# A change to a kernel

A Trainium2 kernel in raw Bass. Each change is traced through the code before it is run; then its result is given, and at the end why.

## The inputs

From the reference program:

~~~python
kernel_name = 'mk_xattn_seq_d2_seqx_r4_e37ab4'
~~~

The reference program's inputs, by name, type and shape:

~~~text
x: float32 [32, 128, 512]
ctx_2048: float32 [32, 128, 512]
mask_Bx1xSxS2_ff0: float32 [32, 1, 128, 128]
L0_xattn_w_qk: float32 [128, 128]
L0_xattn_w_v: float32 [128, 128]
L0_xattn_b_v: float32 [128]
L0_xattn_w_t: float32 [128, 128]
L0_xattn_b_t: float32 [128]
L1_xattn_Wq: float32 [512, 512]
L1_xattn_bq: float32 [512]
L1_xattn_Wk: float32 [512, 128]
L1_xattn_bk: float32 [128]
L1_xattn_Wv: float32 [512, 128]
L1_xattn_bv: float32 [128]
L1_xattn_Wo: float32 [512, 512]
L1_xattn_bo: float32 [512]
L1_xattn_gamma: float32 [512]
L1_xattn_beta: float32 [512]
~~~

## The kernel

This version passes the check below. Parts that the changes do not touch are left out, as marked.

~~~python
from contextlib import ExitStack
import numpy as np
import concourse.bass as bass
from concourse import mybir
F32 = mybir.dt.float32
F32R = mybir.dt.float32r
I32 = mybir.dt.int32
ALU = mybir.AluOpType
ACT = mybir.ActivationFunctionType
AX = mybir.AxisListType
P = 128
B = 32
PAIRS = B // 2
N = 512
KC = N // P
KV = 8
G = 4
HD = 16
# ... lines 19 to 22 left out
A0 = P + 2
# ... lines 24 to 69 stand in the diff
        def sb(name, shape, dt=F32):
            return es.enter_context(nc.sbuf_tensor(name, shape, dt))
        def ps(name, shape):
            return es.enter_context(nc.psum_tensor(name, shape, F32))
# ... lines 74 to 80 stand in the diff
        per_n, ln_eps, quarter, minus_half, three_halves = (
            cst[:, c:c + 1].broadcast_to([P, 2]) for c in range(C_LN, C_ALL))
        ident_r = sb("ident_r", [P, P], F32R)
        cols = sb("cols", [P, G + 3])
        bq_raw, bk_s, bv_s, b0_s = cols[:, 0:G], cols[:, G:G + 1], cols[:, G + 1:G + 2], cols[:, G + 2:G + 3]
        gram_h = sb("gram_h", [P, P], F32R)
        gram_l = sb("gram_l", [P, P], F32R)
        cw_h = sb("cw_h", [P, CW], F32R)
        cw_l = sb("cw_l", [P, CW], F32R)
        cb_s = sb("cb_s", [P, X0])
        att = sb("att", [P, 2, KC, N])
        setup = att[:].rearrange("p a b n -> p (a b n)")
        cw_s = setup[:, 4 * N:4 * N + CW]
        wqk_s, wv_s, wt_s, wtT_s = (setup[:, 5 * N + n * P:5 * N + (n + 1) * P] for n in range(4))
# ... lines 95 to 107 left out
        flag_col = sb("flag_col", [P, 2])
        flag_i = sb("flag_i", [1, 1], I32)
        xs = sb("xs", [P, 2, N])
        ys = sb("ys", [P, 2, N])
# ... lines 112 to 116 left out
        zh = sb("zh", [P, 2, N], F32R)
        zl = sb("zl", [P, 2, N], F32R)
        ta = sb("ta", [P, 2, KC, CW])
        negmax = sb("negmax", [P, 2, KC])
# ... lines 121 to 124 left out
        x2 = sb("x2", [P, KC, 2, P])
        x2h = sb("x2h", [P, KC, 2, P], F32R)
        x2l = sb("x2l", [P, KC, 2, P], F32R)
        eth, etl = x2h, x2l
        kh = sb("kh", [P, 2, P], F32R)
        kl = sb("kl", [P, 2, P], F32R)
        kph = sb("kph", [P, 2, 2, P], F32R)
        kpl = sb("kpl", [P, 2, 2, P], F32R)
        qstack = sb("qstack", [P, KV // 2, 2, G, P], F32R)
        kstack = sb("kstack", [P, 2, KV, P], F32R)
        vts = sb("vts", [P, 2, P])
        v2 = sb("v2", [P, 2, KV, 2 * HD])
        qh = sb("qh", [P, 2, G, P], F32R)
        ql = sb("ql", [P, 2, G, P], F32R)
        maxima = sb("maxima", [P, 2, KV // 2, 2, 2 * G])
# ... lines 140 to 145 stand in the diff
        res, outb = late[:, 0], late[:, 1]
        at = sb("at", [P, N])
        ath = sb("ath", [P, G, P], F32R)
        atl = sb("atl", [P, G, P], F32R)
        bns = sb("bns", [P, 2, 6])
# ... lines 151 to 168 stand in the diff
        x_in = es.enter_context(nc.semaphore("x_in"))
        y_in = es.enter_context(nc.semaphore("y_in"))
        mask_in = es.enter_context(nc.semaphore("mask_in"))
        qstack_in = [es.enter_context(nc.semaphore(f"qstack_in{p}")) for p in range(KV // 2)]
        maxrow_in = [es.enter_context(nc.semaphore(f"maxrow_in{p}")) for p in range(KV // 2)]
# ... lines 174 to 183 left out
        setup_pe = es.enter_context(nc.semaphore("setup_pe"))
        setup_dve = es.enter_context(nc.semaphore("setup_dve"))
# ... lines 186 to 191 left out
        wo_ready = es.enter_context(nc.semaphore("wo_ready"))
        mask_sums_done = es.enter_context(nc.semaphore("mask_sums_done"))
        flag_marks = es.enter_context(nc.semaphore("flag_marks"))
# ... lines 195 to 201 stand in the diff
                return
            eng.wait_ge(sem[name], value)
        RELEASE = {}
# ... lines 205 to 211 stand in the diff
                RELEASE[f"tva{j}{k}"] = ("ta_raw", 4 * j + k, 1)
# ... lines 213 to 229 stand in the diff
            _, prev, back = plan[name]
# ... lines 231 to 242 stand in the diff
            def load_x(pair):
                sp.dma_start(xs[:], x[bass.ts(pair, 2)].rearrange("b c n -> c b n")).then_inc(x_in, 16)
# ... lines 245 to 331 left out
            for j in range(2):
# ... lines 333 to 340 stand in the diff
                wait(pool, "tva_ps", i - 1, 4 * j + 3)
                nc.gpsimd.tensor_tensor(xh[:, j], xs[:, j], one_col, ALU.mult).then_inc(sem["xh_done"], 1)
# ... lines 343 to 402 left out
            def newton_root(q):
# ... lines 404 to 409 left out
                half, t, dev, shift = nv[:, 1], nv[:, 4], nv[:, 5], nv[:, 7]
                wait(pool, "ln_guess", q, 0)
                for old, new in ((yi[:].bitcast(F32), nv[:, 2]), (nv[:, 2], nv[:, 3]), (nv[:, 3], nv[:, 6])):
                    link(op(t, old, old, ALU.mult))
                    link(op(dev, t, half, ALU.mult))
# ... lines 415 to 421 stand in the diff
                    split_x(i + 1, 0)
# ... lines 423 to 437 left out
                if s3 and (s1 or s2):
                    scale_shift(i - 2, 1)
# ... lines 440 to 448 stand in the diff
            for j in range(2):
# ... lines 450 to 461 left out
        @block.tensor
# ... lines 463 to 487 stand in the diff
                mm(o[:, 0:X0], a, cw_l[:, 0:X0], start=False, stop=True).then_inc(sem["tva_ps"], 1)
            def energy(i, plan, j, n):
                name = f"en{j}{n}"
                if n == 0:
# ... lines 492 to 498 stand in the diff
                mm(o, b, zh[:, j], start=False, stop=True).then_inc(sem["en_ps"], 1)
            def attend(i, plan, j, h):
                name = f"b{j}{h}"
                if h == 0:
                    wait(pe, "tv_done", i, j)
# ... lines 504 to 510 stand in the diff
            def ctx_transpose(i, plan, j):
                name = f"et{j}"
                if j == 0:
# ... lines 514 to 543 stand in the diff
                    last = mm(o, wq_l[:, k, g], x2h[:, k], start=False, stop=k == KC - 1)
                last.then_inc(sem["q_ps"], 1)
            def residual_transpose(q, plan, i, j):
                name = f"r{j}"
# ... lines 548 to 554 stand in the diff
                if g == 0:
                    wait(pe, "kb_done", q, 0)
                for j in range(2):
                    for p in range(KV // 2):
                        name = f"mx{g}{p}"
# ... lines 560 to 615 stand in the diff
                    last = mm(o, atl[:, g], wo_h[:, g], start=False, stop=g == G - 1)
                last.then_inc(sem["wo_ps"], 1)
            def iteration(i, plan, s0, s1, s2, masked):
# ... lines 619 to 660 left out
                    energy(i, plan, 1, 3)
# ... lines 662 to 669 stand in the diff
                    attend(i, plan, 0, 0)
                    attend(i, plan, 0, 1)
                if s2:
                    for kv in range(4, KV):
                        scores(q, plan, i, 1, kv, masked)
                if s0:
                    z_project(i, plan, 0)
# ... lines 677 to 687 stand in the diff
                    out_project(q, plan, i, 1)
            iteration(-1, START, True, False, False, False)
# ... lines 690 to 697 stand in the diff
            def rest(masked):
                if masked:
# ... lines 700 to 716 left out
        def _(act):
            ident_f, copy_f, exp_f = ACT.Identity, ACT.Copy, ACT.Exp
# ... lines 719 to 756 stand in the diff
                                         ).then_inc(sem["v2_done"], 1)
            def x2_high(i, j):
                wait(act, "x2_done", i, j)
                wait(act, "v_ps", i, 0)
                nc.scalar.activation(x2h[:, :, j], x2[:, :, j], copy_f).then_inc(sem["x2h_done"], 1)
# ... lines 762 to 781 stand in the diff
                nc.scalar.activation(ath[:], at[:].rearrange("p (g l) -> p g l", g=G), copy_f
                                     ).then_inc(sem["ath_done"], 1)
# ... lines 784 to 789 left out
                                     ).then_inc(sem["nrm_done"], 1)
# ... lines 791 to 802 left out
            def iteration(i, plan, s0, s1, s2, s3, setup=False):
# ... lines 804 to 845 left out
                    exp_energy(i, plan, 1, 3)
# ... lines 847 to 857 stand in the diff
                    z_high(i, plan, 0)
                    z_high(i, plan, 1)
                if s1:
# ... lines 861 to 866 left out
# ... lines 867 to 873 stand in the diff
            iteration(2, FULL, True, True, True, True)
            with act.Fori(3, PAIRS - 1) as i:
                iteration(i, FULL, True, True, True, True)
# ... lines 877 to 880 left out
        def _(dve):
            tt, stt, cp = nc.vector.tensor_tensor, nc.vector.scalar_tensor_tensor, nc.vector.tensor_copy
            nc.vector.memset(cw_s[:, ONE:A0], 0.0)
# ... lines 884 to 899 stand in the diff
            tt(cw_l[:], cw_s, cw_h[:].bitcast(F32), ALU.subtract).then_inc(cw_ready, 1)
# ... lines 901 to 916 left out
            def setup_flag_marks():
                dve.wait_ge(mask_sums_done, 2)
# ... lines 919 to 934 stand in the diff
                wait(dve, "tv_done", i - 1, j)
                nc.vector.reciprocal(rowinv[:, j], rowsum[:, j]).then_inc(sem["rowinv_done"], 1)
            def layer0_out(i, plan, j):
# ... lines 938 to 944 stand in the diff
                nc.vector.reciprocal(colinv[:, j], colneg[:, j]).then_inc(sem["colinv_done"], 1)
                wait(dve, "colinv_done", i, j)
                for m in range(KC):
                    stt(ta[:, j, m, A0:A0 + P], att_v[:, m, 0:P], colinv[:, j, m:m + 1], ta[:, j, m, A0:A0 + P],
                        ALU.mult, ALU.add).then_inc(sem["pre_done"], 1)
                wait(dve, "pre_done", i, 4 * j + 3)
                wait(dve, "x2l_done", i - 1, j)
# ... lines 952 to 982 stand in the diff
                wait(dve, "m_ps", q - 1, 0)
# ... lines 984 to 986 left out
                red(high, heads.unsqueeze(3), AX.X, ALU.max).then_inc(sem["mrow_done"], 1)
                wait(dve, "mrow_done", q, 0)
                red(minus_high, high.bitcast(F32).unsqueeze(3), AX.X, ALU.max, negate=True).then_inc(sem["mrow_done"], 1)
                wait(dve, "mrow_done", q, 1)
                with nc.allow_low_precision(reason="two addends whose difference is rounded once, as the low part"):
                    red(low, maxima[:].rearrange("x t p j m -> x (p j) m t"), AX.X, ALU.add).then_inc(sem["mrow_done"], 1)
# ... lines 993 to 1017 stand in the diff
                nc.vector.bn_stats(bns[:, j], res[:, j]).then_inc(sem["bns_done"], 1)
# ... lines 1019 to 1022 left out
            def finish_last_rows():
# ... lines 1024 to 1029 left out
                tt(outb[:, 1], outb[:, 1], gamma_b[:], ALU.mult).then_inc(last_rows, 1)
                dve.wait_ge(last_rows, 2)
# ... lines 1032 to 1039 stand in the diff
                if s2:
# ... lines 1041 to 1073 left out
                if s1:
# ... lines 1075 to 1077 left out
                    energy_max(i, plan, 1, 2)
# ... lines 1079 to 1090 stand in the diff
                if setup:
                    setup_query_weights()
                    setup_flag_marks()
# ... lines 1094 to 1102 stand in the diff
            setup_kv_weights()
            iteration(0, START, FIRST, True, True, False, False, setup=True)
# ... lines 1105 to 1113 left out
def shape_constants():
    c = np.zeros((P, C_ALL), np.float32)
    c[:, C_ID:C_ID + P] = np.eye(P)
# ... lines 1117 to 1126 stand in the diff
            c[pair * MROWS + row, C_GMASK + g] = 1.0
            c[3 * 32 + row, C_MODD + 2 * j + odd] = 1.0
# ... lines 1129 to 1136 left out
    wo = np.asarray(L1_xattn_Wo).reshape(KV, G, HD, N).transpose(1, 0, 2, 3).reshape(N, N)
# ... lines 1138 to 1152 left out
~~~

## The check

Each version is built for the chip and then run in the instruction-level simulator with its race detector on. The run must end, and the outputs must be finite and agree with the reference within bounds. A version can fail by a data race, a semaphore race, a deadlock, NaN or inf, wrong values, a read of memory that it has not written, or a refusal by the build. The simulator fills memory that was never written with NaN and refuses most reads of bytes that still belong to an earlier tile.

## Change 1, to the kernel above

~~~diff
--- before.py
+++ after.py
@@ -24,46 +24,34 @@
 X0 = A0 + P
 CW = X0 + P
 BW = P + 2
+FLAG = N - 4
+SWAP_HALVES = [(lane + HD) % (2 * HD) for lane in range(2 * HD)]
 MROWS = 2 * 2 * G * 2
 C_ID = 0
 C_KVMASK = C_ID + P
 C_ONES = C_KVMASK + KV
-C_GMASK = C_ONES + 2 * 2 * HD
+C_GMASK = C_ONES + 1
 C_ODD = C_GMASK + G
 C_MODD = C_ODD + 2
 C_LN = C_MODD + 4
 LN_CONSTANTS = (1.0 / N, LN_EPS, 0.25, -0.5, 1.5)
 C_ALL = C_LN + len(LN_CONSTANTS)
-GEN_USES = (
-    [(f"q{g}", 2) for g in range(G)]
-    + [("et0", 1), ("et1", 1), ("r0", 2), ("m", 2), ("mpad", 2), ("r1", 2)]
-    + [("k", 1), ("v", 1)]
-    + [("z0", 0), ("z1", 0), ("wo0", 2), ("vt0", 1), ("vt1", 1), ("wo1", 2)]
+GEN_USES = ()
+WIDE_USES = (
+    [("tva00", 1), ("tva01", 1), ("tva02", 1), ("tva03", 1), ("q0", 2), ("q1", 2), ("en00", 1), ("mx00", 2), ("mx01", 2), ("mx02", 2), ("mx03", 2), ("q2", 2), ("en01", 1), ("mx10", 2), ("mx11", 2), ("mx12", 2), ("mx13", 2), ("q3", 2), ("en02", 1), ("tva10", 1), ("tva11", 1), ("mx20", 2), ("mx21", 2), ("mx22", 2), ("mx23", 2), ("tva12", 1), ("tva13", 1), ("et0", 1), ("et1", 1), ("mx30", 2), ("mx31", 2), ("mx32", 2), ("mx33", 2), ("r0", 2), ("en03", 1), ("en10", 1), ("m", 2), ("r1", 2), ("k", 1), ("v", 1), ("en11", 1), ("en12", 1), ("en13", 1), ("st00", 2), ("st01", 2), ("st02", 2), ("st03", 2), ("st04", 2), ("st05", 2), ("st06", 2), ("st07", 2), ("o00", 2), ("o01", 2), ("st10", 2), ("st11", 2), ("st12", 2), ("st13", 2), ("b00", 1), ("b01", 1), ("st14", 2), ("st15", 2), ("st16", 2), ("st17", 2), ("z0", 0), ("z1", 0), ("wo0", 2), ("o10", 2), ("o11", 2), ("vt", 1), ("b10", 1), ("b11", 1), ("wo1", 2)]
 )
-WIDE_USES = (
-    [(f"tva0{k}", 1) for k in range(KC)]
-    + [("en00", 1)] + [(f"mx0{p}", 2) for p in range(4)] + [("en01", 1)] + [(f"mx1{p}", 2) for p in range(4)]
-    + [("en02", 1)] + [("tva10", 1), ("tva11", 1)] + [(f"mx2{p}", 2) for p in range(4)]
-    + [("tva12", 1), ("tva13", 1)] + [(f"mx3{p}", 2) for p in range(4)]
-    + [("en03", 1), ("en10", 1), ("en11", 1), ("en12", 1), ("en13", 1)]
-    + [(f"st0{kv}", 2) for kv in range(8)]
-    + [(f"st1{kv}", 2) for kv in range(4)] + [("b00", 1), ("b01", 1)]
-    + [(f"st1{kv}", 2) for kv in range(4, KV)] + [("b10", 1), ("b11", 1)]
-)
-GEN_SLOTS, WIDE_SLOTS = 2, 4
-def ring(uses, slots, stages, stages_before):
-    now = [n for n, s in uses if s in stages]
-    before = [n for n, s in uses if s in stages_before]
-    assert len(now) % slots == 0 and len(before) % slots == 0
+GEN_SLOTS, WIDE_SLOTS = 0, 8
+def ring(uses, first, slots, stages, past):
+    at, held = past
+    held = {bank: (name, back + 1) for bank, (name, back) in held.items()}
     plan = {}
-    for at, name in enumerate(now):
-        if at >= slots:
-            plan[name] = (at % slots, now[at - slots], 0)
-        elif before:
-            plan[name] = (at % slots, before[len(before) - slots + at], 1)
-        else:
-            plan[name] = (at % slots, None, 0)
-    return plan
+    for name, stage in uses:
+        if stage in stages:
+            bank = first + at
+            plan[name] = (bank, *held.get(bank, (None, 0)))
+            held[bank] = (name, 0)
+            at = (at + 1) % slots
+    return plan, (at, held)
 def build_xattn(nc, x, ctx, mask, w_qk, w_v, w_t, b_t, Wq, Wk, Wv, Wo, bo, gamma, beta, columns, consts, out):
     es = ExitStack()
     with es:
@@ -74,7 +62,7 @@
         cst = sb("cst", [P, C_ALL])
         ident = cst[:, C_ID:C_ID + P]
         kvmask = cst[:, C_KVMASK:C_KVMASK + KV]
-        ones_eo = cst[:, C_ONES:C_ONES + 4 * HD].rearrange("p (o c) -> p o c", o=2)
+        ones = cst[:, C_ONES:C_ONES + 1]
         gmask = cst[:, C_GMASK:C_GMASK + G]
         parity = cst[:, C_ODD:C_ODD + 2]
         row_heads = cst[96:96 + MROWS, C_MODD:C_MODD + 4]
@@ -140,6 +128,7 @@
         mrow = sb("mrow", [P, KV // 2, 2, 2, 2 * G], F32R)
         mrep = sb("mrep", [P, G, P], F32R)
         prob = sb("prob", [P, KV, G * P])
+        sides = sb("sides", [P, 2, G * P])
         stage_o = prob[:, 0:G]
         stage_kv = x2[:].rearrange("p a j l -> p (a j l)").rearrange("p (w k c) -> p w k c", w=2, k=KC)
         all_masks = prob[:].rearrange("p k n -> p (k n)")
@@ -151,18 +140,15 @@
         mv = sb("mv", [P, 2, 2])
         nv = sb("nv", [P, 8, 2])
         yi = sb("yi", [P, 2], I32)
-        wide = ps("wide", [P, WIDE_SLOTS, N])
-        gen = ps("gen", [P, GEN_SLOTS, N])
-        den = ps("den", [P, N])
-        outt = ps("outt", [P, N])
+        banks = ps("banks", [P, GEN_SLOTS + WIDE_SLOTS, N])
         SEMS = dict(
             xh_done=2, x_split=2, yh_done=2, y_split=2, kb_done=1, kp_done=1, ta_done=4, tv_done=2, xrb_done=2, gam_done=2, out_ready=2, ln_var=6, ln_step=13,
-            z_ps=2, tva_ps=8, et_ps=2, k_ps=1, v_ps=1, vt_ps=2, en_ps=8, b_ps=4,
-            q_ps=4, r_ps=2, mx_ps=16, m_ps=1, st_ps=16, den_ps=2, o_ps=2, wo_ps=2,
+            z_ps=2, tva_ps=8, et_ps=2, k_ps=1, v_ps=1, vt_ps=1, en_ps=8, b_ps=4,
+            q_ps=4, r_ps=2, mx_ps=16, m_ps=1, st_ps=16, o_ps=4, wo_ps=2,
             zh_done=2, exp_done=8, ta_raw=8, eth_done=2, kh_done=1, vts_done=1, v2_done=4, x2h_done=2,
-            qh_done=4, xr_done=2, prob_done=16, ath_done=2, nrm_done=2,
+            qh_done=4, xr_done=2, prob_done=16, side_done=4, ath_done=2, nrm_done=2,
             zl_done=2, negmax_done=8, rowinv_done=2, colneg_done=2, colinv_done=2, pre_done=8,
-            x2_done=2, x2l_done=2, etl_done=2, kl_done=1, ql_done=4, max_done=16, mrow_done=3, mrep_done=1, dinv_done=2,
+            x2_done=2, x2l_done=2, etl_done=2, kl_done=1, ql_done=4, max_done=16, mrow_done=3, mrep_done=1, den_done=2, swap_done=2, dinv_done=2, val_done=2,
             at_done=2, atl_done=2, res_done=2, bns_done=2, ln_sums=1, ln_guess=1,
         )
         sem = {k: es.enter_context(nc.semaphore(k)) for k in SEMS}
@@ -195,7 +181,7 @@
         flag_ps = es.enter_context(nc.semaphore("flag_ps"))
         last_rows = es.enter_context(nc.semaphore("last_rows"))
         flag_ready = es.enter_context(nc.semaphore("flag_ready"))
-        zeros_ready = es.enter_context(nc.semaphore("zeros_ready"))
+        v2_ones = es.enter_context(nc.semaphore("v2_ones"))
         def wait(eng, name, pair, n):
             value = pair * SEMS[name] + (n + 1)
             if isinstance(value, int) and value <= 0:
@@ -205,7 +191,6 @@
         for j in range(2):
             RELEASE[f"z{j}"] = ("zl_done", j, 0)
             RELEASE[f"et{j}"] = ("etl_done", j, 1)
-            RELEASE[f"vt{j}"] = ("v2_done", 2 * j + 1, 1)
             RELEASE[f"r{j}"] = ("xr_done", j, 2)
             RELEASE[f"wo{j}"] = ("res_done", j, 2)
             for k in range(4):
@@ -213,17 +198,22 @@
                 RELEASE[f"en{j}{k}"] = ("exp_done", 4 * j + k, 1)
             for h in range(2):
                 RELEASE[f"b{j}{h}"] = ("pre_done", 4 * j + 2 * h + 1, 1)
+            for odd in range(2):
+                RELEASE[f"o{j}{odd}"] = ("val_done", j, 2)
             for kv in range(KV):
                 RELEASE[f"st{j}{kv}"] = ("prob_done", 8 * j + kv, 2)
         for g in range(G):
             RELEASE[f"q{g}"] = ("ql_done", g, 2)
             for p in range(KV // 2):
                 RELEASE[f"mx{g}{p}"] = ("max_done", 4 * g + p, 2)
-        RELEASE["m"] = RELEASE["mpad"] = ("mrep_done", 0, 2)
+        RELEASE["m"] = ("mrep_done", 0, 2)
+        RELEASE["vt"] = ("v2_done", 3, 1)
         RELEASE["k"] = ("kl_done", 0, 1)
         RELEASE["v"] = ("vts_done", 0, 1)
-        def plans(stages, before):
-            return {**ring(GEN_USES, GEN_SLOTS, stages, before), **ring(WIDE_USES, WIDE_SLOTS, stages, before)}
+        def plans(stages, past):
+            gen, gen_past = ring(GEN_USES, 0, GEN_SLOTS, stages, past[0])
+            wide, wide_past = ring(WIDE_USES, GEN_SLOTS, WIDE_SLOTS, stages, past[1])
+            return {**gen, **wide}, (gen_past, wide_past)
         def slot(plan, name):
             return plan[name][0]
         def wait_slot(eng, plan, name, i):
@@ -231,12 +221,13 @@
             if prev is not None:
                 signal, n, stage = RELEASE[prev]
                 wait(eng, signal, i - back + 1 - stage, n)
-        START = plans((0,), ())
-        FIRST = plans((0, 1), (0,))
-        SECOND = plans((0, 1, 2), (0, 1))
-        FULL = plans((0, 1, 2), (0, 1, 2))
-        NEXT_TO_LAST = plans((1, 2), (0, 1, 2))
-        LAST = plans((2,), (1, 2))
+        START, past = plans((0,), ((0, {}), (0, {})))
+        FIRST, past = plans((0, 1), past)
+        SECOND, past = plans((0, 1, 2), past)
+        FULL, full_past = plans((0, 1, 2), past)
+        assert [p[0] for p in full_past] == [p[0] for p in past]
+        NEXT_TO_LAST, past = plans((1, 2), full_past)
+        LAST, past = plans((2,), past)
         block = es.enter_context(nc.Block())
         @block.sync
         def _(sp):
@@ -333,8 +324,8 @@
                 sp.wait_ge(out_sem[j], 16 * PAIRS)
         @block.gpsimd
         def _(pool):
-            one_col = ones_eo[:, 0, 0:1].broadcast_to([P, N])
-            nc.gpsimd.memset(v2[:], 0.0).then_inc(zeros_ready, 1)
+            one_col = ones.broadcast_to([P, N])
+            nc.gpsimd.memset(v2[:], 1.0).then_inc(v2_ones, 1)
             def split_x(i, j):
                 if j == 0:
                     pool.wait_ge(x_in, i * 16 + 16)
@@ -415,7 +406,18 @@
                     link(op(t, dev, three_halves, ALU.add))
                     link(op(new, t, old, ALU.mult))
                 link(op(shift, shift, nv[:, 6], ALU.mult))
+            def x2_low(i, j):
+                wait(pool, "x2h_done", i, j)
+                wait(pool, "v_ps", i, 0)
+                nc.gpsimd.tensor_tensor(x2l[:, :, j], x2[:, :, j], x2h[:, :, j].bitcast(F32), ALU.subtract).then_inc(sem["x2l_done"], 1)
+            def at_low(q, j):
+                wait(pool, "ath_done", q, j)
+                wait(pool, "wo_ps", q, j - 1)
+                nc.gpsimd.tensor_tensor(atl[:], at[:].rearrange("p (g l) -> p g l", g=G), ath[:].bitcast(F32), ALU.subtract
+                   ).then_inc(sem["atl_done"], 1)
             def iteration(i, s1, s2, s3, split_next):
+                if s2:
+                    x2_low(i - 1, 1)
                 if s3:
                     variance(i - 2)
                 if split_next:
@@ -440,9 +442,15 @@
                 if s1:
                     scale_values(i, 1)
                     spread_k(i)
+                if s2:
+                    at_low(i - 1, 0)
+                if s1:
+                    x2_low(i, 0)
                 if split_next:
                     split_y(i + 1, 0)
                     split_y(i + 1, 1)
+                if s2:
+                    at_low(i - 1, 1)
             pool.wait_ge(cst_in, 16)
             for j in range(2):
                 split_x(0, j)
@@ -463,25 +471,25 @@
         def _(pe):
             mm = nc.tensor.matmul
             pe.wait_ge(wqk_in, 16)
-            mm(gen[:, 0, 0:P], wqk_s, wqk_s, start=True, stop=True)
+            mm(banks[:, 0, 0:P], wqk_s, wqk_s, start=True, stop=True)
             pe.wait_ge(w0_in, 16 * 4)
             pe.wait_ge(cst_in, 16)
-            nc.tensor.transpose(den[:, 0:P], wt_s, ident).then_inc(setup_pe, 1)
+            nc.tensor.transpose(banks[:, 4, 0:P], wt_s, ident).then_inc(setup_pe, 1)
             pe.wait_ge(setup_dve, 2)
-            mm(wide[:, 0, 0:P], wv_s, wtT_s, start=True, stop=True)
-            mm(outt[:, 0:P], b0_s.broadcast_to([P, P]), wtT_s, start=True, stop=True).then_inc(setup_pe, 1)
+            mm(banks[:, 5, 0:P], wv_s, wtT_s, start=True, stop=True)
+            mm(banks[:, 6, 0:P], b0_s.broadcast_to([P, P]), wtT_s, start=True, stop=True).then_inc(setup_pe, 1)
             pe.wait_ge(setup_dve, 3)
             def z_project(i, plan, j):
                 wait(pe, "x_split", i + 1, j)
                 wait_slot(pe, plan, f"z{j}", i)
-                o = gen[:, slot(plan, f"z{j}")]
+                o = banks[:, slot(plan, f"z{j}")]
                 mm(o, gram_h[:], xh[:, j], start=True, stop=False)
                 mm(o, gram_h[:], xl[:, j], start=False, stop=False)
                 mm(o, gram_l[:], xh[:, j], start=False, stop=True).then_inc(sem["z_ps"], 1)
             def tva_project(i, plan, j, k):
                 name = f"tva{j}{k}"
                 wait_slot(pe, plan, name, i)
-                o = wide[:, slot(plan, name)]
+                o = banks[:, slot(plan, name)]
                 a, b = xh[:, j, bass.ts(k, P)], xl[:, j, bass.ts(k, P)]
                 mm(o[:, 0:CW], a, cw_h[:], start=True, stop=False)
                 mm(o[:, 0:CW], b, cw_h[:], start=False, stop=False)
@@ -492,7 +500,7 @@
                     wait(pe, "zl_done", i, j)
                     wait(pe, "y_split", i, j)
                 wait_slot(pe, plan, name, i)
-                o = wide[:, slot(plan, name)]
+                o = banks[:, slot(plan, name)]
                 a, b = yh[:, j, bass.ts(n, P)], yl[:, j, bass.ts(n, P)]
                 mm(o, a, zh[:, j], start=True, stop=False)
                 mm(o, a, zl[:, j], start=False, stop=False)
@@ -504,7 +512,7 @@
                 wait_slot(pe, plan, name, i)
                 for half in range(2):
                     m = 2 * h + half
-                    o = wide[:, slot(plan, name), half * 256:half * 256 + BW]
+                    o = banks[:, slot(plan, name), half * 256:half * 256 + BW]
                     for n in range(KC):
                         last = mm(o, att[:, j, n, bass.ts(m, P)], ta[:, j, n, 0:BW], start=n == 0, stop=n == KC - 1)
                 last.then_inc(sem["b_ps"], 1)
@@ -514,30 +522,31 @@
                     pe.wait_ge(y_in, i * 16 + 16)
                 wait_slot(pe, plan, name, i)
                 for k in range(KC):
-                    last = nc.tensor.transpose(gen[:, slot(plan, name), bass.ts(k, P)], ys[:, j, bass.ts(k, P)], ident)
+                    last = nc.tensor.transpose(banks[:, slot(plan, name), bass.ts(k, P)], ys[:, j, bass.ts(k, P)], ident)
                 last.then_inc(sem["et_ps"], 1)
             def kv_project(i, plan, name, n, done):
                 if isinstance(i, int) and i == 0:
                     pe.wait_ge(wkv_ready, 1)
                 wait(pe, "etl_done", i, 1)
                 wait_slot(pe, plan, name, i)
-                o = gen[:, slot(plan, name), 0:2 * P]
+                o = banks[:, slot(plan, name), 0:2 * P]
                 for k in range(KC):
                     mm(o, wkv_h[:, n, k], eth[:, k], start=k == 0, stop=False)
                     mm(o, wkv_h[:, n, k], etl[:, k], start=False, stop=False)
                     last = mm(o, wkv_l[:, n, k], eth[:, k], start=False, stop=k == KC - 1)
                 last.then_inc(sem[done], 1)
-            def v_transpose(i, plan, j):
-                name = f"vt{j}"
+            def v_transpose(i, plan):
                 wait(pe, "vts_done", i, 0)
-                wait_slot(pe, plan, name, i)
-                nc.tensor.transpose(gen[:, slot(plan, name), 0:P], vts[:, j], ident).then_inc(sem["vt_ps"], 1)
+                wait_slot(pe, plan, "vt", i)
+                for j in range(2):
+                    last = nc.tensor.transpose(banks[:, slot(plan, "vt"), bass.ts(j, P)], vts[:, j], ident)
+                last.then_inc(sem["vt_ps"], 1)
             def q_project(q, plan, i, g):
                 name = f"q{g}"
                 if g == 0:
                     wait(pe, "x2l_done", q, 1)
                 wait_slot(pe, plan, name, i)
-                o = gen[:, slot(plan, name), 0:2 * P]
+                o = banks[:, slot(plan, name), 0:2 * P]
                 for k in range(KC):
                     mm(o, wq_h[:, k, g], x2h[:, k], start=k == 0, stop=False)
                     mm(o, wq_h[:, k, g], x2l[:, k], start=False, stop=False)
@@ -548,7 +557,7 @@
                 wait(pe, "x2_done", q, j)
                 wait_slot(pe, plan, name, i)
                 for k in range(KC):
-                    last = nc.tensor.transpose(gen[:, slot(plan, name), bass.ts(k, P)], x2[:, k, j], ident)
+                    last = nc.tensor.transpose(banks[:, slot(plan, name), bass.ts(k, P)], x2[:, k, j], ident)
                 last.then_inc(sem["r_ps"], 1)
             def max_scores(q, plan, i, g, masked):
                 wait(pe, "ql_done", q, g)
@@ -560,56 +569,52 @@
                         if j == 0:
                             wait_slot(pe, plan, name, i)
                         rows = slice(32 * p, 32 * p + 32)
-                        last = mm(wide[:, slot(plan, name), 2 * P * j:2 * P * (j + 1)], qh[rows, j, g], kph[rows, j],
+                        last = mm(banks[:, slot(plan, name), 2 * P * j:2 * P * (j + 1)], qh[rows, j, g], kph[rows, j],
                                   start=True, stop=not masked)
                         if j == 1 and not masked:
                             last.then_inc(sem["mx_ps"], 1)
                 if masked:
                     for p in range(KV // 2):
                         for j in range(2):
-                            last = mm(wide[:, slot(plan, f"mx{g}{p}"), 2 * P * j:2 * P * (j + 1)], ident,
+                            last = mm(banks[:, slot(plan, f"mx{g}{p}"), 2 * P * j:2 * P * (j + 1)], ident,
                                       mk[:, j].unsqueeze(1).broadcast_to([P, 2, P]), start=False, stop=True)
                         last.then_inc(sem["mx_ps"], 1)
             def max_spread(q, plan, i):
                 wait(pe, "mrow_done", q, 2)
                 wait_slot(pe, plan, "m", i)
-                wait_slot(pe, plan, "mpad", i)
-                mm(gen[:, slot(plan, "m")], mrow[:].rearrange("x p j t m -> x (p j t m)"),
+                mm(banks[:, slot(plan, "m")], mrow[:].rearrange("x p j t m -> x (p j t m)"),
                    ident_r[:].unsqueeze(1).broadcast_to([P, G, P]), start=True, stop=True).then_inc(sem["m_ps"], 1)
             def scores(q, plan, i, j, kv, masked):
                 name = f"st{j}{kv}"
                 if j == 0 and kv == 0:
                     pe.wait_ge(kstack_in, (q + 1) * 16 * 3 * (KV // 2))
-                if j == 0 and kv % 2 == 0:
-                    pe.wait_ge(qstack_in[kv // 2], (q + 1) * 16 * 3)
-                    pe.wait_ge(maxrow_in[kv // 2], (q + 1) * 16)
+                odd, p = kv // 4, kv % 4
+                if j == 0 and odd == 0:
+                    pe.wait_ge(qstack_in[p], (q + 1) * 16 * 3)
+                    pe.wait_ge(maxrow_in[p], (q + 1) * 16)
                 wait_slot(pe, plan, name, i)
-                o = wide[:, slot(plan, name)]
-                last = mm(o, kstack[:, j, kv], qstack[:, kv // 2, j], start=True, stop=not masked)
+                o = banks[:, slot(plan, name)]
+                last = mm(o, kstack[:, j, 2 * p + odd], qstack[:, p, j], start=True, stop=not masked)
                 if masked:
                     last = mm(o, mk[:, j], ident.unsqueeze(1).broadcast_to([P, G, P]), start=False, stop=True)
                 last.then_inc(sem["st_ps"], 1)
-            def weigh(q, j, dst, operand, done):
-                wait(pe, "prob_done", q, 8 * j + 7)
-                wait(pe, "at_done", q, j - 1)
-                for odd in range(2):
-                    for p in range(KV // 2):
-                        last = mm(dst[32 * p:32 * p + 32, :], operand(2 * p + odd, odd), prob[:, 2 * p + odd],
-                                  start=odd == 0, stop=odd == 1, tile_position=(0, 32 * p))
-                last.then_inc(sem[done], 1)
-            def denominators(q, j):
-                weigh(q, j, den, lambda kv, odd: ones_eo[:, odd], "den_ps")
-            def values(q, j):
-                if j == 0:
+            def values(q, plan, i, j, odd):
+                name = f"o{j}{odd}"
+                if j == 0 and odd == 0:
                     wait(pe, "v2_done", q, 3)
-                weigh(q, j, outt, lambda kv, odd: v2[:, j, kv], "o_ps")
+                wait(pe, "prob_done", q, 8 * j + 4 * odd + 3)
+                wait_slot(pe, plan, name, i)
+                for p in range(KV // 2):
+                    last = mm(banks[32 * p:32 * p + 32, slot(plan, name)], v2[:, j, 2 * p + odd], prob[:, 2 * p + odd],
+                              start=True, stop=True, tile_position=(0, 32 * p))
+                last.then_inc(sem["o_ps"], 1)
             def out_project(q, plan, i, j):
                 name = f"wo{j}"
                 if isinstance(i, int) and i == 1 and j == 0:
                     pe.wait_ge(wo_ready, 1)
                 wait(pe, "atl_done", q, j)
                 wait_slot(pe, plan, name, i)
-                o = gen[:, slot(plan, name)]
+                o = banks[:, slot(plan, name)]
                 for g in range(G):
                     mm(o, ath[:, g], wo_h[:, g], start=g == 0, stop=False)
                     mm(o, ath[:, g], wo_l[:, g], start=False, stop=False)
@@ -662,8 +667,8 @@
                 if s2:
                     for kv in range(KV):
                         scores(q, plan, i, 0, kv, masked)
-                    denominators(q, 0)
-                    values(q, 0)
+                    values(q, plan, i, 0, 0)
+                    values(q, plan, i, 0, 1)
                     for kv in range(4):
                         scores(q, plan, i, 1, kv, masked)
                 if s1:
@@ -677,11 +682,10 @@
                     z_project(i, plan, 1)
                 if s2:
                     out_project(q, plan, i, 0)
-                    denominators(q, 1)
-                    values(q, 1)
-                if s1:
-                    v_transpose(i, plan, 0)
-                    v_transpose(i, plan, 1)
+                    values(q, plan, i, 1, 0)
+                    values(q, plan, i, 1, 1)
+                if s1:
+                    v_transpose(i, plan)
                     attend(i, plan, 1, 0)
                     attend(i, plan, 1, 1)
                 if s2:
@@ -690,8 +694,9 @@
             pe.wait_ge(cw_ready, 1)
             iteration(0, FIRST, True, True, False, False)
             pe.wait_ge(flag_marks, 1)
-            mm(den[0:1, 0:1], flag_col[:, 0:1], ones_eo[:, 0, 0:1], start=True, stop=False)
-            mm(den[0:1, 0:1], flag_col[:, 1:2], ones_eo[:, 0, 0:1], start=False, stop=True).then_inc(flag_ps, 1)
+            flag = banks[0:1, slot(FIRST, "b11"), FLAG:FLAG + 1]
+            mm(flag, flag_col[:, 0:1], ones[:, 0:1], start=True, stop=False)
+            mm(flag, flag_col[:, 1:2], ones[:, 0:1], start=False, stop=True).then_inc(flag_ps, 1)
             pe.wait_ge(wq_ready, 1)
             pe.wait_ge(flag_ready, 1)
             any_mask = pe.value_load(flag_i[0:1, 0:1], min_val=0, max_val=1)
@@ -719,38 +724,38 @@
             def z_high(i, plan, j):
                 wait(act, "z_ps", i + 1, j)
                 wait(act, "en_ps", i, 4 * j + 3)
-                nc.scalar.activation(zh[:, j], gen[:, slot(plan, f"z{j}")], copy_f).then_inc(sem["zh_done"], 1)
+                nc.scalar.activation(zh[:, j], banks[:, slot(plan, f"z{j}")], copy_f).then_inc(sem["zh_done"], 1)
             def exp_energy(i, plan, j, n):
                 wait(act, "negmax_done", i, 4 * j + n)
                 wait(act, "b_ps", i - 1, 2 * j + 1)
-                nc.scalar.activation(att[:, j, n], wide[:, slot(plan, f"en{j}{n}")], exp_f,
+                nc.scalar.activation(att[:, j, n], banks[:, slot(plan, f"en{j}{n}")], exp_f,
                                      bias=negmax[:, j, n:n + 1], accum_out=rowsum[:, j, n:n + 1]
                                      ).then_inc(sem["exp_done"], 1)
             def tva_raw(i, plan, j, k):
                 wait(act, "tva_ps", i, 4 * j + k)
                 wait(act, "b_ps", i - 1, 2 * j + 1)
                 wait(act, "x2_done", i - 1, j)
-                nc.scalar.activation(ta[:, j, k], wide[:, slot(plan, f"tva{j}{k}"), 0:CW], copy_f
+                nc.scalar.activation(ta[:, j, k], banks[:, slot(plan, f"tva{j}{k}"), 0:CW], copy_f
                                      ).then_inc(sem["ta_raw"], 1)
             def ctx_high(i, plan, j):
                 wait(act, "et_ps", i, j)
                 wait(act, "q_ps", i - 1, 3)
-                nc.scalar.activation(eth[:, :, j], gen[:, slot(plan, f"et{j}")].rearrange("p (k s) -> p k s", k=KC),
+                nc.scalar.activation(eth[:, :, j], banks[:, slot(plan, f"et{j}")].rearrange("p (k s) -> p k s", k=KC),
                                      copy_f).then_inc(sem["eth_done"], 1)
             def k_high(i, plan):
                 wait(act, "k_ps", i, 0)
                 wait(act, "kb_done", i - 1, 0)
-                nc.scalar.activation(kh[:], gen[:, slot(plan, "k"), 0:2 * P].rearrange("p (j s) -> p j s", j=2),
+                nc.scalar.activation(kh[:], banks[:, slot(plan, "k"), 0:2 * P].rearrange("p (j s) -> p j s", j=2),
                                      ident_f, bias=bk_s).then_inc(sem["kh_done"], 1)
             def v_biased(i, plan):
                 wait(act, "v_ps", i, 0)
-                wait(act, "vt_ps", i - 1, 1)
-                nc.scalar.activation(vts[:], gen[:, slot(plan, "v"), 0:2 * P].rearrange("p (j s) -> p j s", j=2),
+                wait(act, "vt_ps", i - 1, 0)
+                nc.scalar.activation(vts[:], banks[:, slot(plan, "v"), 0:2 * P].rearrange("p (j s) -> p j s", j=2),
                                      ident_f, bias=bv_s).then_inc(sem["vts_done"], 1)
             def v_place(i, plan, j):
-                wait(act, "vt_ps", i, j)
-                wait(act, "o_ps", i - 1, 1)
-                src = gen[:, slot(plan, f"vt{j}"), 0:P].rearrange("p (k o d) -> p k o d", o=2, d=HD)
+                wait(act, "vt_ps", i, 0)
+                wait(act, "o_ps", i - 1, 3)
+                src = banks[:, slot(plan, "vt"), bass.ts(j, P)].rearrange("p (k o d) -> p k o d", o=2, d=HD)
                 dst = v2[:, j].rearrange("p (k o) c -> p k o c", o=2)
                 for odd in range(2):
                     nc.scalar.activation(dst[:, :, odd, HD * odd:HD * odd + HD], src[:, :, odd], copy_f
@@ -762,20 +767,31 @@
             def q_high(q, plan, g):
                 wait(act, "q_ps", q, g)
                 wait(act, "st_ps", q - 1, 15)
-                nc.scalar.activation(qh[:, :, g], gen[:, slot(plan, f"q{g}"), 0:2 * P].rearrange("p (j l) -> p j l", j=2),
+                nc.scalar.activation(qh[:, :, g], banks[:, slot(plan, f"q{g}"), 0:2 * P].rearrange("p (j l) -> p j l", j=2),
                                      ident_f, bias=bq_s[:, g:g + 1]).then_inc(sem["qh_done"], 1)
             def residual(q, plan, j):
                 wait(act, "r_ps", q, j)
                 wait(act, "nrm_done", q - 1, j)
-                nc.scalar.activation(res[:, j], gen[:, slot(plan, f"r{j}")], copy_f).then_inc(sem["xr_done"], 1)
+                nc.scalar.activation(res[:, j], banks[:, slot(plan, f"r{j}")], copy_f).then_inc(sem["xr_done"], 1)
             def exp_scores(q, plan, j, kv):
                 wait(act, "st_ps", q, 8 * j + kv)
-                if kv == 0:
-                    wait(act, "o_ps", q, j - 1)
+                odd, p = kv // 4, kv % 4
+                if p == 0:
+                    wait(act, "o_ps", q, 2 * (j - 1) + odd)
                     if isinstance(q, int) and q == 0 and j == 0:
                         act.wait_ge(wo_ready, 1)
-                nc.scalar.activation(prob[:, kv], wide[:, slot(plan, f"st{j}{kv}")], exp_f
+                nc.scalar.activation(prob[:, 2 * p + odd], banks[:, slot(plan, f"st{j}{kv}")], exp_f
                                      ).then_inc(sem["prob_done"], 1)
+            def keep_denominators(q, plan, j):
+                wait(act, "o_ps", q, 2 * j)
+                wait(act, "at_done", q, j - 1)
+                nc.scalar.activation(sides[:, 0], banks[:, slot(plan, f"o{j}0")], ident_f, scale=parity[:, 1:2]
+                                     ).then_inc(sem["side_done"], 1)
+            def keep_values(q, plan, j):
+                wait(act, "o_ps", q, 2 * j + 1)
+                wait(act, "at_done", q, j - 1)
+                nc.scalar.activation(sides[:, 1], banks[:, slot(plan, f"o{j}1")], ident_f, scale=parity[:, 1:2]
+                                     ).then_inc(sem["side_done"], 1)
             def at_high(q, j):
                 wait(act, "at_done", q, j)
                 wait(act, "wo_ps", q, j - 1)
@@ -847,11 +863,15 @@
                 if s2:
                     for kv in range(KV):
                         exp_scores(q, plan, 0, kv)
+                    keep_denominators(q, plan, 0)
+                    keep_values(q, plan, 0)
                     for kv in range(4):
                         exp_scores(q, plan, 1, kv)
                     at_high(q, 0)
                     for kv in range(4, KV):
                         exp_scores(q, plan, 1, kv)
+                    keep_denominators(q, plan, 1)
+                    keep_values(q, plan, 1)
                 if s1:
                     x2_high(i, 0)
                 if s0:
@@ -867,7 +887,7 @@
                 if s2:
                     at_high(q, 1)
             act.wait_ge(w0_in, 16 * 4)
-            act.wait_ge(zeros_ready, 1)
+            act.wait_ge(v2_ones, 1)
             iteration(-1, START, True, False, False, False)
             iteration(0, FIRST, True, True, False, False, setup=True)
             iteration(1, SECOND, True, True, True, False)
@@ -884,16 +904,16 @@
             nc.vector.memset(cb_s[:, ONE:ONE + 1], 1.0)
             nc.vector.memset(cb_s[:, ONE + 1:ONE + 2], 0.0)
             dve.wait_ge(setup_pe, 1)
-            cp(gram_h[:], gen[:, 0, 0:P]).then_inc(setup_dve, 1)
-            cp(wtT_s, den[:, 0:P]).then_inc(setup_dve, 1)
+            cp(gram_h[:], banks[:, 0, 0:P]).then_inc(setup_dve, 1)
+            cp(wtT_s, banks[:, 4, 0:P]).then_inc(setup_dve, 1)
             dve.wait_ge(setup_dve, 1)
-            tt(gram_l[:], gen[:, 0, 0:P], gram_h[:].bitcast(F32), ALU.subtract).then_inc(setup_dve, 1)
+            tt(gram_l[:], banks[:, 0, 0:P], gram_h[:].bitcast(F32), ALU.subtract).then_inc(setup_dve, 1)
             dve.wait_ge(cst_in, 16)
             cp(cw_s[:, X0:CW], ident)
-            cp(cw_s[:, A0:X0], den[:, 0:P])
+            cp(cw_s[:, A0:X0], banks[:, 4, 0:P])
             dve.wait_ge(setup_pe, 2)
-            cp(cb_s[:, 0:P], outt[:, 0:P])
-            cp(cw_s[:, 0:P], wide[:, 0, 0:P]).then_inc(setup_dve, 1)
+            cp(cb_s[:, 0:P], banks[:, 6, 0:P])
+            cp(cw_s[:, 0:P], banks[:, 5, 0:P]).then_inc(setup_dve, 1)
             dve.wait_ge(setup_dve, 4)
             cp(cw_h[:], cw_s).then_inc(setup_dve, 1)
             dve.wait_ge(setup_dve, 5)
@@ -919,16 +939,16 @@
                 nc.vector.tensor_scalar(flag_col[:], mask_sums[:], 0.0, None, ALU.not_equal).then_inc(flag_marks, 1)
             def setup_flag_value():
                 dve.wait_ge(flag_ps, 1)
-                nc.vector.tensor_scalar(flag_i[:], den[0:1, 0:1], 1.0, None, ALU.min).then_inc(flag_ready, 1)
+                nc.vector.tensor_scalar(flag_i[:], banks[0:1, slot(FIRST, "b11"), FLAG:FLAG + 1], 1.0, None, ALU.min).then_inc(flag_ready, 1)
             def z_low(i, plan, j):
                 wait(dve, "zh_done", i + 1, j)
                 wait(dve, "en_ps", i, 4 * j + 3)
-                tt(zl[:, j], gen[:, slot(plan, f"z{j}")], zh[:, j].bitcast(F32), ALU.subtract
+                tt(zl[:, j], banks[:, slot(plan, f"z{j}")], zh[:, j].bitcast(F32), ALU.subtract
                    ).then_inc(sem["zl_done"], 1)
             def energy_max(i, plan, j, n):
                 wait(dve, "en_ps", i, 4 * j + n)
                 wait(dve, "exp_done", i - 1, 4 * j + n)
-                nc.vector.tensor_reduce(negmax[:, j, n:n + 1], wide[:, slot(plan, f"en{j}{n}")],
+                nc.vector.tensor_reduce(negmax[:, j, n:n + 1], banks[:, slot(plan, f"en{j}{n}")],
                                         AX.X, ALU.max, negate=True).then_inc(sem["negmax_done"], 1)
             def row_inverse(i, j):
                 wait(dve, "exp_done", i, 4 * j + 3)
@@ -938,7 +958,7 @@
                 wait(dve, "b_ps", i, 2 * j + 1)
                 first, second = slot(plan, f"b{j}0"), slot(plan, f"b{j}1")
                 assert second == first + 1
-                att_v = wide[:, first:first + 2].rearrange("p a (b c) -> p (a b) c", b=2)
+                att_v = banks[:, first:first + 2].rearrange("p a (b c) -> p (a b) c", b=2)
                 nc.vector.tensor_scalar(colneg[:, j], att_v[:, :, ONE], -1.0, -COL_EPS, ALU.mult, ALU.add
                                         ).then_inc(sem["colneg_done"], 1)
                 wait(dve, "colneg_done", i, j)
@@ -952,31 +972,27 @@
                 wait(dve, "r_ps", i - 1, j)
                 stt(x2[:, :, j], ta[:, j, :, A0:A0 + P], 0.0, ta[:, j, :, X0:CW], ALU.max, ALU.add
                     ).then_inc(sem["x2_done"], 1)
-            def x2_low(i, j):
-                wait(dve, "x2h_done", i, j)
-                wait(dve, "v_ps", i, 0)
-                tt(x2l[:, :, j], x2[:, :, j], x2h[:, :, j].bitcast(F32), ALU.subtract).then_inc(sem["x2l_done"], 1)
             def ctx_low(i, plan, j):
                 wait(dve, "eth_done", i, j)
                 wait(dve, "q_ps", i - 1, 3)
-                tt(etl[:, :, j], gen[:, slot(plan, f"et{j}")].rearrange("p (k s) -> p k s", k=KC),
+                tt(etl[:, :, j], banks[:, slot(plan, f"et{j}")].rearrange("p (k s) -> p k s", k=KC),
                    eth[:, :, j].bitcast(F32), ALU.subtract).then_inc(sem["etl_done"], 1)
             def k_low(i, plan):
                 wait(dve, "kh_done", i, 0)
                 wait(dve, "kp_done", i - 1, 0)
-                stt(kl[:], gen[:, slot(plan, "k"), 0:2 * P].rearrange("p (j s) -> p j s", j=2), bk_s,
+                stt(kl[:], banks[:, slot(plan, "k"), 0:2 * P].rearrange("p (j s) -> p j s", j=2), bk_s,
                     kh[:].bitcast(F32), ALU.add, ALU.subtract).then_inc(sem["kl_done"], 1)
             def q_low(q, plan, g):
                 wait(dve, "qh_done", q, g)
                 wait(dve, "st_ps", q - 1, 15)
-                stt(ql[:, :, g], gen[:, slot(plan, f"q{g}"), 0:2 * P].rearrange("p (j l) -> p j l", j=2),
+                stt(ql[:, :, g], banks[:, slot(plan, f"q{g}"), 0:2 * P].rearrange("p (j l) -> p j l", j=2),
                     bq_s[:, g:g + 1], qh[:, :, g].bitcast(F32), ALU.add, ALU.subtract).then_inc(sem["ql_done"], 1)
             def score_max(q, plan, g, p):
                 wait(dve, "mx_ps", q, 4 * g + p)
                 if g == 0 and p == 0:
                     wait(dve, "mrow_done", q - 1, 2)
                 nc.vector.tensor_reduce(maxima[:, 0, p, :, 2 * g:2 * g + 2],
-                                        wide[:, slot(plan, f"mx{g}{p}")].rearrange("x (j o s) -> x j o s", j=2, o=2),
+                                        banks[:, slot(plan, f"mx{g}{p}")].rearrange("x (j o s) -> x j o s", j=2, o=2),
                                         AX.X, ALU.max, negate=True).then_inc(sem["max_done"], 1)
             def max_split(q):
                 wait(dve, "max_done", q, 15)
@@ -993,25 +1009,29 @@
             def max_rows(q, plan):
                 wait(dve, "m_ps", q, 0)
                 wait(dve, "st_ps", q - 1, 15)
-                tt(mrep[:], gen[:, slot(plan, "m")].rearrange("p (g l) -> p g l", g=G),
+                tt(mrep[:], banks[:, slot(plan, "m")].rearrange("p (g l) -> p g l", g=G),
                    gmask.unsqueeze(2).broadcast_to([P, G, P]), ALU.mult).then_inc(sem["mrep_done"], 1)
+            def join_sides(q, plan, j):
+                even, odd = (banks[:, slot(plan, f"o{j}{o}")] for o in range(2))
+                wait(dve, "side_done", q, 2 * j)
+                wait(dve, "o_ps", q, 2 * j + 1)
+                stt(sides[:, 0], odd, parity[:, 0:1], sides[:, 0], ALU.mult, ALU.add).then_inc(sem["den_done"], 1)
+                wait(dve, "den_done", q, j)
+                wait(dve, "side_done", q, 2 * j + 1)
+                stt(sides[:, 1], even, parity[:, 0:1], sides[:, 1], ALU.mult, ALU.add).then_inc(sem["val_done"], 1)
+                nc.vector.stream_shuffle(sides[:, 0], sides[:, 0], SWAP_HALVES).then_inc(sem["swap_done"], 1)
             def inverse_denominators(q, j):
-                wait(dve, "den_ps", q, j)
-                wait(dve, "atl_done", q + j - 1, 1 - j)
-                nc.vector.reciprocal(at[:], den[:]).then_inc(sem["dinv_done"], 1)
+                wait(dve, "swap_done", q, j)
+                nc.vector.reciprocal(sides[:, 0], sides[:, 0]).then_inc(sem["dinv_done"], 1)
             def weigh_out(q, j):
                 wait(dve, "dinv_done", q, j)
-                wait(dve, "o_ps", q, j)
-                tt(at[:], outt[:], at[:], ALU.mult).then_inc(sem["at_done"], 1)
-            def at_low(q, j):
-                wait(dve, "ath_done", q, j)
-                wait(dve, "wo_ps", q, j - 1)
-                tt(atl[:], at[:].rearrange("p (g l) -> p g l", g=G), ath[:].bitcast(F32), ALU.subtract
-                   ).then_inc(sem["atl_done"], 1)
+                wait(dve, "val_done", q, j)
+                wait(dve, "atl_done", q + j - 1, 1 - j)
+                tt(at[:], sides[:, 1], sides[:, 0], ALU.mult).then_inc(sem["at_done"], 1)
             def residual_add(q, plan, j):
                 wait(dve, "wo_ps", q, j)
                 wait(dve, "xrb_done", q, j)
-                tt(res[:, j], gen[:, slot(plan, f"wo{j}")], res[:, j], ALU.add).then_inc(sem["res_done"], 1)
+                tt(res[:, j], banks[:, slot(plan, f"wo{j}")], res[:, j], ALU.add).then_inc(sem["res_done"], 1)
             def row_statistics(q, j):
                 wait(dve, "res_done", q, j)
                 wait(dve, "ln_var", q - 1, 5)
@@ -1032,8 +1052,6 @@
                 tt(outb[:, 1], outb[:, 1], beta_b[:], ALU.add).then_inc(last_rows, 1)
             def iteration(i, past, plan, s0, s1, s2, s3, setup=False):
                 q = i - 1
-                if s2:
-                    x2_low(q, 1)
                 if s3:
                     residual_add(i - 2, past, 1)
                     row_statistics(i - 2, 1)
@@ -1079,12 +1097,11 @@
                     energy_max(i, plan, 1, 3)
                     row_inverse(i, 1)
                 if s2:
+                    join_sides(q, plan, 0)
                     inverse_denominators(q, 0)
                     weigh_out(q, 0)
-                    at_low(q, 0)
                 if s1:
                     layer0_out(i, plan, 0)
-                    x2_low(i, 0)
                 if s0:
                     z_low(i, plan, 0)
                     z_low(i, plan, 1)
@@ -1094,9 +1111,9 @@
                 if s2:
                     residual_add(q, plan, 0)
                     row_statistics(q, 0)
+                    join_sides(q, plan, 1)
                     inverse_denominators(q, 1)
                     weigh_out(q, 1)
-                    at_low(q, 1)
                 if s1:
                     layer0_out(i, plan, 1)
             iteration(-1, None, START, True, False, False, False)
@@ -1117,10 +1134,7 @@
     for k in range(KV):
         c[HD * k:HD * (k + 1), C_KVMASK + k] = 1.0
         c[HD * k:HD * (k + 1), C_ODD + k % 2] = 1.0
-    ones = c[:, C_ONES:C_ONES + 4 * HD].reshape(P, 2, 2 * HD)
-    ones[:, 0, :HD] = 1.0
-    ones[:, 1, HD:] = 1.0
-    c[:, C_ONES:C_ONES + 4 * HD] = ones.reshape(P, -1)
+    c[:, C_ONES] = 1.0
     for pair in range(KV // 2):
         for row in range(MROWS):
             j, g, odd = row // (4 * G), row // 2 % G, row % 2
~~~

### Trace

1. The diff, hunk by hunk.
- Constants: `FLAG` = 508, `SWAP_HALVES`, one ones column; `WIDE_USES` lists every use; `GEN_USES = ()`, slots 0 and 8; `ring` carries `past`.
- `ones`, new SBUF `sides`; `wide`, `gen`, `den`, `outt` become `banks` [128, 8, 512].
- `SEMS`: `vt_ps` 1, `o_ps` 4, new `side_done`, `den_done`, `swap_done`, `val_done`; `RELEASE` gains `o{j}{odd}`, `vt`.
- Pool: `v2` set to 1.0; `x2_low`, `at_low` move in from the DVE.
- PE: setup in banks 0, 4, 5, 6; one `v_transpose`; `scores` reordered; `values` per `odd`; flag at column 508 of `b11`'s bank.
- ACT: `keep_denominators`, `keep_values`. DVE: `join_sides`, in-place shuffle and reciprocal.

2. The ring. `plans` calls `ring` with `slots` 0, but `uses` is empty, so `% slots` is never evaluated. Stage 1 uses: tva 8, en 8, et 2, k, v, vt, b 4 = 25. Stage 2: q 4, mx 16, r 2, m 1, st 16, o 4, wo 2 = 45. Stage 0: 2. FULL holds 72 = 9 x 8, so the position assert holds. START ends at 2, FIRST (27 uses) at 29 mod 8 = 5. PSUM is 8 banks of 2 KiB, exactly full.

3. Adjacent `b` banks. In FULL, 43 names precede `st00`, so `st00..07` are indices 43-50, `o00` 51, `o01` 52, `st10..13` 53-56, `b00` 57, `b01` 58, `st14..17` 59-62, `z0` 63, `z1` 64, `wo0` 65, `o10` 66, `o11` 67, `vt` 68, `b10` 69, `b11` 70, `wo1` 71. With offset 5, `b00`, `b01` take banks 6, 7 and `b10`, `b11` banks 2, 3. In FIRST (offset 2) twenty names come first: tva0 4, en00-02 3, tva1 4, et 2, en03, en10, k, v, en11-13, so `b00` is index 20, bank 6, `b01` 7, `z0` 0, `z1` 1, `vt` 2, `b10` 3, `b11` 4. That gives 27 uses with `b11` at index 26, as counted. NEXT_TO_LAST drops z: `b10` index 67, (67+5) mod 8 = 0, `b11` 1. Every assert holds.

4. Setup banks. `z0` in START takes bank 0 after `setup_dve` 3, which the `gram_l` read of bank 0 increments. FIRST puts `tva02`, `tva03`, `en00` in banks 4, 5, 6 with no previous holder; `pe.wait_ge(cw_ready, 1)` precedes them, and `cw_ready` follows `setup_dve` 4 and 5, issued behind the copies from banks 4, 6, 5 on the FIFO vector queue. Setup reads of banks 4 and 0 can overlap matmuls into 5 and 6, different banks.

5. The flag. The PE issues `mm(flag, ..., start=True)` into bank 4, partition 0, column 508, after iteration 0 and `flag_marks`. `b11` occupies columns 0-129 and 256-385, so 508 is a different address; matmuls complete in order, so `b11`'s sums are finished and only bits are cleared. Can another engine be on bank 4 then? `layer0_out(0, FIRST, 1)` reads `banks[:, 3:5]` once `b_ps` reaches 4. In the DVE iteration `setup_flag_marks()` comes in the `if setup` block, before the final `layer0_out(i, plan, 1)`. So `flag_marks` can already be 1 when the PE finishes `attend(0, 1, 1)`; the flag matmuls then follow at once, and the DVE's `colneg` read of `att_v[:, :, ONE]` and the `stt` reads of bank 4, all 128 partitions, wait only on `b_ps`. Nothing makes them wait on `flag_ps`, and the PE waits on no `pre_done` before the flag write. The Trainium skill, "PSUM — Partial Sum Buffer", states that two engines on one bank and quadrant collide even at different addresses. The old flag lived in `den`, unused in iteration 0. This is an unordered write and read of bank 4, quadrant 0. The call of `setup_flag_value` is left out; even placed ahead of `layer0_out(0, 1)` it would order them, and lines 1090-1102 show no such call after `setup_flag_marks()`, while an earlier place would deadlock on `flag_ps`. It therefore runs after iteration 0, too late.

6. Next user of bank 4. In SECOND the index with (idx+5) mod 8 = 4 is 7, `mx00`; it waits on `pre_done` for `b11`, and the PE has passed `flag_ready`. That closes.

7. Values layout. `v2[:, j, kv]` has V in half `odd` and ones in the other. Bank `o{j}0`, rows 32p..+15 hold values of head 2p, rows +16..+31 its denominator; bank `o{j}1` the reverse for head 2p+1. `parity[:, 1]` is 1 on upper halves. `sides[:, 0]` = even denominators (upper) + odd denominators (lower); the swap moves each beside its values. `sides[:, 1]` = odd values (upper) + even values (lower). The product matches the old `at`. `scores` writes step kv for head `2p+odd`, and `exp_scores` stores it in `prob[:, 2p+odd]`; `values(odd)` waits `prob_done` 8j+4odd+3, the last of its four.

8. Banks of `o`. ACT reads `even`, then `odd`. The DVE's first `stt` reads `odd` after `side_done` 2j only, at which point ACT starts `keep_values`, reading the same `odd` bank after `o_ps` 2j+1. Both are released by the same events, and neither waits for the other. The same skill page counts a ScalarE read against a VectorE read as a collision. This arises first in iteration 1, for q = 0, j = 0. The second `stt` reads `even` after `side_done` 2j+1, which is ordered. `val_done` follows both `side_done` counts and `den_done`, so the release of both banks is sound.

9. Slot waits for deadlock. `st16` (61) follows `st10`; `st14` (59) reuses `o00` (51) and needs `val_done` for j = 0. The DVE runs `join_sides(q, 0)` after `row_inverse(i, 1)`, needing only `keep_*`, which ACT issues before `exp_scores(1, 0..3)`. ACT's `at_high(q, 0)` needs `at_done`, also available then. `wo0` (65) reuses `b00` and needs `pre_done` 1 from `layer0_out(i, 0)`, next on the DVE, and `atl_done` from the pool. `z0` follows `st12`. `vt` follows `st15`, `wo1` follows `z0`. The pool's `at_low(i-1, 0)` stands behind `scale_values(i, 1)` and `spread_k(i)`, whose waits are left out. `x2_low(i, 0)` waits `x2h_done`, `v_ps`. `x2_low(i-1, 1)` opens the pool iteration, before `q0` needs `x2l_done`. The order of the first part of the PE iteration is left out; no cycle shows in the printed lines.

10. Other new accesses. The shuffle reads `sides[:, 0]` after the `den_done` wait; the reciprocal waits `swap_done`; ACT's rewrite waits `at_done` j-1. Pool operands are all SBUF, and the pool already writes float32r `xh`. Each `stt` has one PSUM input. `v_place` waits `o_ps` (i-1, 3). `sides` adds 4 KiB per partition; the total cannot be formed. On the in-place `stream_shuffle` the Trainium skill does not say.

11. Weighing. No printed line makes the build refuse, and the arithmetic holds. The flag write against the `b11` reads in bank 4 is unordered on every schedule and is met first, at the end of iteration 0; the ACT and DVE reads of the `odd` bank come second. Both touch disjoint bytes or only read, so a byte-level check could let them through, leaving some room for a pass. The forecast is a PSUM bank conflict.

Verdict before the run: it fails with a data race (chance of passing: 25 in 100).

### Result

The version failed with a data race.

~~~text
PsumBankConflict: PSUM bank conflict (core 0): PE WRITE(banks) and the earlier DVE READ(banks) both use PSUM bank 4, partitions 0-31, and nothing orders them: the earlier instruction is DVE instruction #45 and engine PE is only synchronized with DVE instructions through #44.
Prior Instruction I-5243 : DVE TensorScalarPtr wait:S[b_ps]>=4 out=[dt.float32@colneg_set+4:[[8, 128], [1, 4]]] in=[dt.float32@banks_set+1664:[[4096, 128], [256, 4]], -1, -0.0000001] op0=AluOpType.mult reverse0=False op1=AluOpType.add reverse1=False apply_transpose=False is_tensor_scalar_addr=False is_scalar_tensor_tensor=False is_tensor_tensor_scan=False negate_second_output=False  update:S[colneg_done]++1
Current Instruction I-1154 :  PE Matmult wait:S[flag_marks]>=1 out=[dt.float32@banks_set+2556:[[4096, 1], [1, 1]]] in=[dt.float32@cst_set+136:[[152, 128], [1, 1]], dt.float32@flag_col_set:[[2, 128], [1, 1]]] start_tensor_calc=True stop_tensor_calc=False tile_size=(128, 32) tile_position=(0, 0) 
~~~

## Trying a fix

Step 5 found this fault: I-1154 is the first flag matmul, column 508 of bank 4, and I-5243 is `colneg` for `b11`, DVE instruction #45, beyond the #44 known to PE. A repair needs `pre_done` 8 before the flag. Step 8's unordered reads of the `odd` bank also need ordering.

~~~diff
--- before.py
+++ after.py
@@ -695,4 +695,5 @@
             iteration(0, FIRST, True, True, False, False)
             pe.wait_ge(flag_marks, 1)
+            wait(pe, "pre_done", 0, 7)
             flag = banks[0:1, slot(FIRST, "b11"), FLAG:FLAG + 1]
             mm(flag, flag_col[:, 0:1], ones[:, 0:1], start=True, stop=False)
@@ -1014,9 +1015,8 @@
             def join_sides(q, plan, j):
                 even, odd = (banks[:, slot(plan, f"o{j}{o}")] for o in range(2))
-                wait(dve, "side_done", q, 2 * j)
+                wait(dve, "side_done", q, 2 * j + 1)
                 wait(dve, "o_ps", q, 2 * j + 1)
                 stt(sides[:, 0], odd, parity[:, 0:1], sides[:, 0], ALU.mult, ALU.add).then_inc(sem["den_done"], 1)
                 wait(dve, "den_done", q, j)
-                wait(dve, "side_done", q, 2 * j + 1)
                 stt(sides[:, 1], even, parity[:, 0:1], sides[:, 1], ALU.mult, ALU.add).then_inc(sem["val_done"], 1)
                 nc.vector.stream_shuffle(sides[:, 0], sides[:, 0], SWAP_HALVES).then_inc(sem["swap_done"], 1)
~~~

The eighth `pre_done` increment follows every DVE read of the `b11` bank, and `layer0_out(0, FIRST, 1)` waits for nothing that PE issues after the flag, so no cycle arises. `join_sides` now starts after both ACT copies, which do not depend on it for the same `j`. The left-out place of `setup_flag_value` likely follows iteration 0; an earlier place would already have deadlocked. Iterations from 1 on have not run yet, so a hidden fault in their left-out waits remains the main risk. Chance of passing: 72 in 100.

The patched version passed the check.

The pass bears out the flag wait, which is a cure: it orders the pair that the message names. The `join_sides` hunk was not tested alone, so the pass does not show that the check needed it; it rests on the skill page's rule for two reads. The version was not run on a chip. Given up are two overlaps: flag matmuls with `b11` reads, first `stt` with `keep_values`. The forecast guessed at left-out lines; its "an earlier place would already have deadlocked" is false between `setup_flag_marks()` and the last `layer0_out`. A `setup_flag_value()` call there could replace the `pre_done` wait.

## Why change 1 failed

The deciding rule comes from the message and from the Trainium skill, "PSUM — Partial Sum Buffer": two engines on one bank and quadrant collide even at different addresses. Before the change the flag went to `den`, a separate bank, ordered by `cw_ready` behind the DVE's setup reads and by `flag_ready` for what followed.

By that page a chip would raise `PSUM_COLLISION` and could return wrong reads when the accesses overlap (not run).

The trace in hindsight. The forecast was right. Step 5 decided it, with the true pair and bank. Its placing of `setup_flag_value` was inferred around left-out lines; the pass of the patched version agrees with it, since a call ahead of the last `layer0_out` of iteration 0 would now deadlock. Step 6 holds: index 7 of `SECOND` is `mx00`, and it waits on `pre_done` for `b11`. Step 9's left-out waits brought no deadlock in the patched version. Step 11's doubt is settled for a write against a read: the checker flags disjoint bytes in one bank. For two reads no run shows it. The second fault, step 8's ACT and DVE reads of `odd`, was not reached in the failing run; the patched version removes it by waiting for `side_done` 2j+1 before the first `stt`.

To carry over. When a change folds a private PSUM tensor into a shared ring of banks, check that each one-off write, such as a flag matmul, is ordered before or after every other engine's access to that bank and quadrant. An unused column in the bank gives no protection.
